# A change to a kernel

A Trainium2 kernel in raw Bass. Each change is traced through the code before it is run; then its result is given, and at the end why.

## The inputs

The reference program's inputs, by name, type and shape:

~~~text
L0_attn_x: float32 [1, 2048, 128]
L0_attn_W_disp: float32 [128, 256]
L0_attn_W_val: float32 [128, 128]
L0_attn_rel_pos_emb: float32 [64, 16]
L0_attn_W_strain: float32 [16, 16]
L0_attn_W_pos: float32 [16, 16]
L0_attn_W_bond: float32 [16, 1]
L0_attn_W_dmg: float32 [16, 16]
L0_attn_b_dmg: float32 [16]
L0_attn_W_dmg_out: float32 [16, 1]
L0_attn_b_dmg_out: float32 [1]
L0_attn_W_cproj: float32 [128, 128]
L0_ffn_m1: float32 [128, 64]
L0_ffn_m2: float32 [64, 8, 64]
L0_ffn_mb: float32 [8, 64]
L0_ffn_w1: float32 [128, 8, 64]
L0_ffn_w2: float32 [64, 8, 128]
L0_ffn_b2: float32 [128]
L1_attn_in_proj_w: float32 [512, 128]
L1_attn_out_proj_w: float32 [128, 256]
L1_attn_conv_w_f: float32 [256, 4]
L1_attn_conv_b_f: float32 [256]
L1_attn_x_proj_w_f: float32 [40, 256]
L1_attn_dt_proj_w_f: float32 [256, 8]
L1_attn_dt_proj_b_f: float32 [256]
L1_attn_A_log_f: float32 [256, 16]
L1_attn_D_f: float32 [256]
L1_attn_conv_w_r: float32 [256, 4]
L1_attn_conv_b_r: float32 [256]
L1_attn_x_proj_w_r: float32 [40, 256]
L1_attn_dt_proj_w_r: float32 [256, 8]
L1_attn_dt_proj_b_r: float32 [256]
L1_attn_A_log_r: float32 [256, 16]
L1_attn_D_r: float32 [256]
L1_ffn_Wg: float32 [128, 128]
L1_ffn_bg: float32 [128]
L1_ffn_We: float32 [8, 128, 128]
L1_ffn_be: float32 [8, 128]
L2_attn_in_proj_w: float32 [384, 128]
L2_attn_in_proj_b: float32 [384]
L2_attn_out_proj_w: float32 [128, 128]
L2_attn_out_proj_b: float32 [128]
L2_attn_Qp_w: float32 [64, 128]
L2_attn_Qp_b: float32 [64]
L2_attn_Kp_w: float32 [64, 128]
L2_attn_Kp_b: float32 [64]
L2_attn_Vp_w: float32 [128, 128]
L2_attn_Vp_b: float32 [128]
L2_attn_lam: float32 []
L2_attn_ff1_w: float32 [512, 128]
L2_attn_ff1_b: float32 [512]
L2_attn_ff2_w: float32 [128, 512]
L2_attn_ff2_b: float32 [128]
L2_attn_ln1_g: float32 [128]
L2_attn_ln1_b: float32 [128]
L2_attn_ln2_g: float32 [128]
L2_attn_ln2_b: float32 [128]
L2_ffn_w1_w: float32 [512, 128]
L2_ffn_w1_s: float32 [512]
L2_ffn_w2_w: float32 [512, 128]
L2_ffn_w2_s: float32 [512]
L2_ffn_h1_w: float32 [512, 512]
L2_ffn_h1_s: float32 [512]
L2_ffn_h2_w: float32 [512, 512]
L2_ffn_h2_s: float32 [512]
L2_ffn_w3_w: float32 [128, 512]
L2_ffn_w3_s: float32 [128]
L3_attn_w_qkv: float32 [384, 128]
L3_attn_w_o: float32 [128, 128]
L3_ffn_w_gate: int32 [384, 128]
L3_ffn_w_up: int32 [384, 128]
L3_ffn_w_down: int32 [128, 384]
~~~

## The kernel

This version passes the check below. Parts that the changes do not touch are left out, as marked.

~~~python
from contextlib import ExitStack
import concourse.bass as bass
from concourse import mybir
P = 128
T = 2048
TB = T // P
C = 128
CH = 512
NCH = T // CH
F32 = mybir.dt.float32
BF16 = mybir.dt.bfloat16
I32 = mybir.dt.int32
# ... lines 13 to 18 left out
        self.eng, self.sem, self.n, self.base = eng, sem, 0, 0
# ... lines 20 to 34 left out
    def sem(self, name):
        return self.ctx.enter_context(self.nc.semaphore(f"{self.tag}_{name}"))
class Shared:
    pass
def setup_shared(nc, ctx, g, x_dram):
# ... lines 40 to 42 left out
    g.ident = r.sb("ident", [P, P])
# ... lines 44 to 47 left out
    g.ps = ctx.enter_context(nc.psum_tensor("ps", [P, 8 * CH], F32))
    g.x_loaded = [r.sem("x_loaded%d" % q) for q in range(NCH)]
    zeroed, ready = r.sem("ident_zeroed"), r.sem("consts_ready")
    with nc.Block() as block:
        @block.sync
        def _(sp):
            rows = x_dram.rearrange("a (b p) c -> p (a b) c", p=P)
            for q in range(NCH):
                sp.dma_start(g.X[:, 4 * q:4 * q + 4, :], rows[:, 4 * q:4 * q + 4, :]).then_inc(g.x_loaded[q], 16)
        @block.gpsimd
        def _(pool):
            pool.memset(g.ident[:, :], 0.0).then_inc(zeroed, 1)
            pool.wait_ge(zeroed, 1)
            pool.affine_select(out=g.ident[:, :], in_=g.ident[:, :], compare_op=ALU.not_equal, fill=1.0,
                               base=0, pattern=[[-1, P]], channel_multiplier=1).then_inc(ready, 1)
        @block.vector
        def _(dve):
            dve.memset(g.ones[:, :], 1.0).then_inc(ready, 1)
            dve.memset(g.eps[:, :], 1.0e-5).then_inc(ready, 1)
def keep_clock(pe, g, at, count):
    for _ in range(count):
        pe.matmul(g.ps[:, at:at + P], g.ident[:, :], g.ident[:, :], start=True, stop=True)
class Statistics:
    def __init__(self, g, sem, bn=None, mv=None):
        self.bn, self.mv = g.bn if bn is None else bn, g.mv if mv is None else mv
        self.sem, self.n = sem, 0
# ... lines 74 to 78 left out
    def gather(self, eng, blocks):
        eng.wait_ge(self.sem, self.n)
        for b in blocks:
            ins = eng.bn_aggr(self.mv[:, b, :], self.bn[:, b, :])
        return ins
def layernorm_transpose(nc, g, tag, load=None, src=None, affine=None, natural=None, transposed=True, known=False):
    src = g.X if src is None else src
    with ExitStack() as ctx:
# ... lines 87 to 94 left out
        steps, var_ready, std_ready = r.sem("steps"), r.sem("var_ready"), r.sem("std_ready")
# ... lines 96 to 99 left out
        with nc.Block() as block:
            @block.sync
            def _(sp):
                if load is not None:
                    n = load(sp, loads)
                    sp.wait_ge(loads, 16 * n)
            @block.vector
            def _(dve):
# ... lines 108 to 116 left out
                dve.nop().then_inc(var_ready, 1)
# ... lines 118 to 129 left out
                if not plain:
# ... lines 131 to 133 left out
                    dve.tensor_tensor(xn[:, :, :], xn[:, :, :], affine[1].unsqueeze(1).broadcast_to([P, TB, C]), ALU.add).then_inc(norm_ready, TB // 2)
# ... lines 135 to 138 left out
            def _(act):
                act.wait_ge(var_ready, 1)
                act.activation(sd[:, :], ve[:, :], ACT.Sqrt).then_inc(std_ready, 1)
                act.wait_ge(scale_ready, 1)
                for b in range(1, TB, 2):
                    act.activation(xn[:, b, :], src[:, b, :], ACT.Identity, bias=nm[:, b:b + 1], scale=rs[:, b:b + 1]).then_inc(norm_act, 1)
                for q in range(0, NCH if transposed else 0, 2):
                    act.wait_ge(tr_ready, q + 1)
                    act.copy(g.hT[:, q * CH:(q + 1) * CH], g.ps[:, q * CH:(q + 1) * CH]).then_inc(ht_ready, 1)
            @block.tensor
            def _(pe):
                if transposed and load is not None and tag != "ln0":
                    keep_clock(pe, g, 7 * CH, 20)
                for b in range(TB if transposed else 0):
                    pe.wait_ge(norm_ready if b % 2 == 0 or affine is not None else norm_act, b // 2 + 1 if affine is None else TB // 2)
                    last = pe.transpose(g.ps[:, b * P:(b + 1) * P], xn[:, b, :], g.ident[:, :])
                    if b % 4 == 3:
                        last.then_inc(tr_ready, 1)
# ... lines 157 to 181 left out
class LayerNorm:
    def __init__(self, nc, g, ctx, tag, load, first_bank, known=False):
        r = Room(nc, ctx, tag)
        self.g, self.load, self.at = g, load, first_bank * CH
# ... lines 186 to 190 left out
        self.steps, self.var_ready, self.std_ready, self.scale_ready = r.sem("steps"), r.sem("var_ready"), r.sem("std_ready"), r.sem("scale_ready")
# ... lines 192 to 209 left out
    def copy(self, eng, fn, q):
        eng.wait_ge(self.turned, q + 1)
        fn(self.g.hT[:, q * CH:(q + 1) * CH], self.g.ps[:, self.at + q * CH:self.at + (q + 1) * CH]).then_inc(self.copied[q % 2], 1)
# ... lines 213 to 222 left out
        step = Steps(dve, self.steps)
# ... lines 224 to 249 left out
def bond_attention(nc, g, I):
# ... lines 251 to 256 left out
    TPG = 8
    TPP = GPP * TPG
# ... lines 259 to 263 left out
    with ExitStack() as ctx:
# ... lines 265 to 281 left out
        with ExitStack() as ctx2:
            r2 = Room(nc, ctx2, "l0w")
# ... lines 284 to 313 left out
            sel, zr, head_mask = r2.sem("mask_steps"), r2.sem("zeroed"), r2.sem("head_mask_ready")
            built, tr_ps, tr_sb = r2.sem("blocks_built"), r2.sem("wd_transposed"), r2.sem("wdT_copied")
            comb, pos_ps = r2.sem("weights_combined"), r2.sem("pos_in_psum")
            ln = LayerNorm(nc, g, ctx2, "ln0", load, 4)
            with nc.Block() as block:
                @block.sync
                def _(sp):
                    ln.sync(sp)
                    sp.wait_ge(zr, 1)
                    for par in range(2):
                        for b in range(4):
                            sp.dma_start(band[par, b], zero[:, :]).then_inc(band_zeroed, 16)
# ... lines 326 to 339 left out
                def _(act):
                    ln.scalar(act)
# ... lines 342 to 358 left out
                def _(dve):
# ... lines 360 to 365 left out
                    def combine():
# ... lines 367 to 372 left out
                        dve.tensor_copy(wposr[:, :, :], wpos[:, :].unsqueeze(1).broadcast_to([BD, HH, BD])).then_inc(built, 1)
# ... lines 374 to 422 left out
        def place(s):
            p, rest = divmod(s, TPP)
            dg, rest = divmod(rest, TPG)
            k, n = divmod(rest, 4)
            return p, p // 2, p % 2, dg, k, n
# ... lines 428 to 431 left out
        with nc.Block() as block:
# ... lines 433 to 558 left out
            def _(dve):
# ... lines 560 to 607 left out
                def normalise(p):
# ... lines 609 to 615 left out
                    dve.tensor_tensor(O[:, :, hf * W:(hf + 1) * W].rearrange("p b (h e) -> p b h e", e=HS), vp[:, :, :, 0:HS],
                                      rs[:, :, :].unsqueeze(3).broadcast_to([P, 4, HH, HS]), ALU.mult).then_inc(o_done, 1)
# ... lines 618 to 665 left out
                def late_normalise(h):
# ... lines 667 to 672 left out
                    dve.tensor_tensor(O[:, bs, W:2 * W].rearrange("p b (h e) -> p b h e", e=HS), vp[:, :, :, 0:HS],
                                      rs[:, bs, :].unsqueeze(3).broadcast_to([P, 2, HH, HS]), ALU.mult).then_inc(o_done, 1)
# ... lines 675 to 703 left out
            def _(pool):
                for s in range(NT):
                    p, q, hf, dg, k, n = place(s)
                    if s % TPG in D_AT:
                        continue
                    out, _, i = slot(s)
                    if s % TPP == 0:
                        pool.wait_ge(atb_ready, p + 1)
                    if i >= NP_:
                        pool.wait_ge(reduced, (i - NP_) // NP_ * TPG + i % NP_ + 1)
                    pool.tensor_tensor(out, window(s), atb[:, p % 2, :].unsqueeze(1).broadcast_to([P, 4, CH]),
                                       ALU.subtract).then_inc(diff_pool, 1)
# ... lines 716 to 783 left out
def masked_ffn(nc, g, I):
# ... lines 785 to 787 left out
    with ExitStack() as ctx:
# ... lines 789 to 796 left out
        def load(sp, s):
# ... lines 798 to 802 left out
            sp.dma_start(b2[:, :], I["L0_ffn_b2"].rearrange("(a c) -> a c", a=1).broadcast_to([P, C])).then_inc(s, 16)
# ... lines 804 to 811 left out
        lr_ps, lr_sb, const, steps = r.sem("lr_in_psum"), r.sem("lr_copied"), r.sem("const_ready"), r.sem("steps")
# ... lines 813 to 815 left out
        with nc.Block() as block:
            @block.gpsimd
            def _(pool):
                pool.iota(pri[:, :], [[-1, D2]], base=D2, channel_multiplier=0, allow_small_or_imprecise_dtypes=True).then_inc(const, 1)
                pool.tensor_tensor(g.X[:, :, :], g.X[:, :, :], b2[:, :].unsqueeze(1).broadcast_to([P, TB, C]), ALU.add).then_inc(xb, 1)
                pool.wait_ge(const, 2)
                for b in range(TB):
                    pool.wait_ge(hot, b + 1)
                    if b >= 2:
                        pool.wait_ge(act_ready, b - 1)
                    pool.tensor_tensor(pr[:, b % 2, :].rearrange("p (x y) -> p x y", x=D1), eq[:, b % 2, :].rearrange("p (x y) -> p x y", x=D1),
                                       pri[:, :].unsqueeze(1).broadcast_to([P, D1, D2]), ALU.mult).then_inc(tied, 1)
# ... lines 828 to 878 left out
            def _(act):
                for q in range(NCH):
                    act.wait_ge(lr_ps, q + 1)
                    act.copy(lr[0:DL, q * CH:(q + 1) * CH], g.ps[0:DL, (4 + q) * CH:(5 + q) * CH]).then_inc(lr_sb, 1)
                for b in range(TB + 1):
                    if b < TB:
# ... lines 885 to 887 left out
                        act.copy(midT[:, b % 2, :], g.ps[:, (4 + b % 2) * CH:(5 + b % 2) * CH]).then_inc(mt, 1)
                    if b:
                        act.wait_ge(yps, b)
                        act.copy(g.X[:, b - 1, :], g.ps[:, (6 + (b - 1) % 2) * CH:(6 + (b - 1) % 2) * CH + C]).then_inc(xad, 1)
            @block.vector
            def _(dve):
                step = Steps(dve, steps)
                dve.memset(lr[DL:DL + 1, :], 1.0).then_inc(const, 1)
                grp = lambda ap: ap.rearrange("p (x y) -> p x y", x=D1)
                def mask(b):
# ... lines 898 to 902 left out
                    ins = dve.tensor_tensor(grp(eq[:, b % 2, :]), lg, mx[:, b % 2, :].unsqueeze(2).broadcast_to([P, D1, D2]), ALU.is_equal)
                    step(ins)
                    dve.nop().then_inc(hot, 1)
                    dve.nop().then_inc(eqd, 1)
                def pick(b):
# ... lines 908 to 910 left out
                    step(dve.tensor_tensor(grp(eq[:, b % 2, :]), p3, px[:, b % 2, :].unsqueeze(2).broadcast_to([P, D1, D2]), ALU.is_equal))
# ... lines 912 to 921 left out
def mamba(nc, g, I):
    DI, NS, KW, R = 256, 16, 4, 8
    HV = DI // P
    DIRS = ("f", "r")
    PADT = KW - 1
    NB = 2 * NS
    with ExitStack() as ctx:
        r = Room(nc, ctx, "l1a")
        win = r.sb("win", [C, 2 * DI])
# ... lines 931 to 936 left out
        Al = r.sb("A", [P, 2, HV, NS])
        Dp = r.sb("D", [P, 2, HV])
        xc = r.sb("xc", [P, 2, HV, T])
        dt = r.sb("dt", [P, 2, HV, T])
        dtx = r.sb("dtx", [P, 2, HV, T])
        U = r.sb("U", [P, HV, T])
        bcd = nc.dram_tensor("l1a_bc", [2, NB, T], F32, kind="Internal").ap()
        def load(sp, s):
# ... lines 945 to 949 left out
            ld(win[:, :], I["L1_attn_in_proj_wT"])
            ld(wout[:, :, :], I["L1_attn_out_proj_wT"].rearrange("(h p) c -> p h c", p=P))
            for i, d in enumerate(DIRS):
# ... lines 953 to 960 left out
                ld(Dp[:, i, :], I[f"L1_attn_D_{d}"].rearrange("(h p) -> p h", p=P))
            return n
        layernorm_transpose(nc, g, "ln2", load)
        TH = T // 2
        NBS = 3
        Bs = r.sb("Bs", [P, NBS, TH])
        b_loaded = [r.sem("b_loaded%d" % k) for k in range(NBS)]
        sz = xc[:, 0, :, :]
        with ExitStack() as ctx1:
            r1 = Room(nc, ctx1, "l1p")
            xi = r1.sb("xi", [P, HV, PADT + T + PADT])
            ef = r1.sb("e", [P, HV, T])
            u = r1.sb("u", [P, HV, T])
            wxT = r1.sb("wxT", [R, 2, HV, P])
            wv = r1.sb("wv", [P, 2, HV, DI])
            bc = [dt[0:NB, 1, 0, :], dt[0:NB, 1, 1, :]]
            e = [ef[:, :, :], xi[:, :, 0:T]]
            xps, xcp, convd, sil = r1.sem("x_in_psum"), r1.sem("x_copied"), r1.sem("conv_done"), r1.sem("silu_done")
            wtr, wtc, wvp, wvc = r1.sem("wx_transposed"), r1.sem("wxT_copied"), r1.sem("wv_in_psum"), r1.sem("wv_copied")
# ... lines 980 to 986 stand in the diff
                @block.sync
                def _(sp):
                    for i in range(2):
                        sp.wait_ge(bccp, i + 1)
                        sp.dma_start(bcd[i], bc[i]).then_inc(stored[i], 16)
                        sp.wait_ge(stored[i], 16)
# ... lines 993 to 998 stand in the diff
                        for q in range(NCH):
                            mm = pe.matmul(g.ps[:, h * T + q * CH:h * T + (q + 1) * CH], win[:, h * P:(h + 1) * P],
                                           g.hT[:, q * CH:(q + 1) * CH], start=True, stop=True)
                        mm.then_inc(xps, 1)
                    pe.wait_ge(xcp, 2)
                    for i in range(2):
                        for k in range(HV):
                            n = HV * i + k
                            mm = pe.transpose(g.ps[0:R, n * P:(n + 1) * P], wx[:, i, k, NB:], g.ident[:, :])
# ... lines 1008 to 1015 left out
                    def v_half(i, h, k):
                        for q in range(NCH):
                            mm = pe.matmul(g.ps[:, v_at(i, h) + q * CH:v_at(i, h) + (q + 1) * CH], wv[:, i, k, h * P:(h + 1) * P],
                                           xc[:, i, k, q * CH:(q + 1) * CH], start=(k == 0), stop=(k == HV - 1))
                        return mm
                    def rows(i):
                        for q in range(NCH):
                            for k in range(HV):
                                mm = pe.matmul(g.ps[0:NB, i * T + q * CH:i * T + (q + 1) * CH], wx[:, i, k, 0:NB], xc[:, i, k, q * CH:(q + 1) * CH],
                                               start=(k == 0), stop=(k == HV - 1))
                        mm.then_inc(bcps, 1)
                    def z_rows(h):
                        for q in range(NCH):
                            mm = pe.matmul(g.ps[:, h * T + q * CH:h * T + (q + 1) * CH], win[:, DI + h * P:DI + (h + 1) * P],
                                           g.hT[:, q * CH:(q + 1) * CH], start=True, stop=True)
                        mm.then_inc(zps, 1)
                    for k in range(HV):
                        pe.wait_ge(sil, k + 1)
# ... lines 1034 to 1039 left out
                    pe.wait_ge(sil, 2 * HV)
# ... lines 1041 to 1055 left out
                def _(act):
                    act.activation(Al[:, :, :, :], Al[:, :, :, :], ACT.Exp).then_inc(aready, 1)
                    for h in range(HV):
                        act.wait_ge(xps, h + 1)
                        act.copy(xi[:, h, PADT:PADT + T], g.ps[:, h * T:(h + 1) * T]).then_inc(xcp, 1)
                    act.wait_ge(wtr, 1)
                    act.copy(wxT[:, :, :, :].rearrange("r i k p -> r (i k p)"), g.ps[0:R, 0:CH]).then_inc(wtc, 1)
                    act.wait_ge(wvp, 1)
                    act.copy(wv[:, :, :, :].rearrange("p i k d -> p (i k d)"), g.ps[:, CH:3 * CH]).then_inc(wvc, 1)
                    def silu(n):
                        act.wait_ge(convd, n + 1)
                        act.activation(xc[:, n // HV, n % HV, :], xc[:, n // HV, n % HV, :], ACT.Silu).then_inc(sil, 1)
                    def copy_rows(i):
                        act.wait_ge(bcps, i + 1)
                        act.copy(bc[i], g.ps[0:NB, i * T:(i + 1) * T]).then_inc(bccp, 1)
                    def split(n):
                        i, h = divmod(n, HV)
# ... lines 1073 to 1078 left out
                    def exps(n):
                        i, h = divmod(n, HV)
                        act.wait_ge(vcp, n + 1)
                        act.activation(e[i][:, h, :], e[i][:, h, :], ACT.Exp, scale=-1.0).then_inc(ed, 1)
                    def logs(n):
                        i, h = divmod(n, HV)
# ... lines 1085 to 1106 left out
                    for h in range(HV):
                        act.wait_ge(zps, h + 1)
                        act.wait_ge(dtd, HV)
                        act.wait_ge(skipd, HV)
                        act.activation(sz[:, h, :], g.ps[:, h * T:(h + 1) * T], ACT.Silu)
                @block.vector
                def _(dve):
                    step = Steps(dve, steps)
# ... lines 1115 to 1118 left out
                    def conv(n):
                        i, h = divmod(n, HV)
                        dve.wait_ge(xcp, h + 1)
                        at = [(k if i == 0 else 2 * PADT - k) for k in range(KW)]
                        step(dve.tensor_scalar(xc[:, i, h, :], xi[:, h, at[0]:at[0] + T], cw[:, i, h, 0:1], cb[:, i, h:h + 1], ALU.mult, ALU.add))
                        for k in range(1, KW):
                            ins = dve.scalar_tensor_tensor(xc[:, i, h, :], xi[:, h, at[k]:at[k] + T], cw[:, i, h, k:k + 1], xc[:, i, h, :],
                                                           ALU.mult, ALU.add)
# ... lines 1127 to 1140 stand in the diff
                        if i:
                            dve.wait_ge(ld_, h + 1)
                        dve.tensor_scalar(u[:, h, :], e[i][:, h, :], 1.0, None, ALU.add).then_inc(ud, 1)
                    def softplus(n):
                        i, h = divmod(n, HV)
                        dve.wait_ge(ud, n + 1)
                        dve.wait_ge(ld_, n + 1)
                        step(dve.scalar_tensor_tensor(u[:, h, :], u[:, h, :], 1.0, e[i][:, h, :], ALU.subtract, ALU.subtract))
                        step(dve.tensor_tensor(dt[:, i, h, :], dt[:, i, h, :], u[:, h, :], ALU.subtract))
                        dve.wait_ge(relud, n + 1)
                        step(dve.tensor_tensor(dt[:, i, h, :], dtx[:, i, h, :], dt[:, i, h, :], ALU.add))
                    def times_x(n):
                        i, h = divmod(n, HV)
# ... lines 1154 to 1161 stand in the diff
                    times_x(0)
                    softplus(1)
                    one_more(2)
                    one_more(3)
                    times_x(1)
                    softplus(2)
# ... lines 1168 to 1170 left out
        NG = 4
        SPG = NS * HV
        M = NG * SPG
        NCS, NDB, NHC = 4, 5, 4
        EVERY, LAG = 3, 2
        with ExitStack() as ctx2:
            r2 = Room(nc, ctx2, "l1s")
            Cs = r2.sb("Cs", [P, NCS, TH])
            db = r2.sb("dBx", [P, NDB, TH])
            hc = r2.sb("hc", [P, NHC, TH])
            state = r2.sb("state", [P, 2, SPG])
            hs = r2.sb("h_for_pool", [P, 2, TH])
# ... lines 1183 to 1189 stand in the diff
                n, h = divmod(rest, HV)
                i, half = ((0, 0), (0, 1), (1, 1), (1, 0))[gr]
                return gr, i, half, n, h
            def hpair(m):
# ... lines 1194 to 1199 stand in the diff
                if m - pool_turns(m):
                    eng.wait_ge(weighed, m - pool_turns(m))
                if pool_turns(m):
                    eng.wait_ge(weighed_pool, pool_turns(m))
            with nc.Block() as block:
                @block.sync
                def _(sp):
                    for k in range(M // HV):
                        gr, i, half, n, h = place(HV * k)
                        at = slice(half * TH, (half + 1) * TH)
                        if k >= NBS:
                            sp.wait_ge(dbd, HV * (k - NBS + 1))
                            sp.dma_start(Bs[:, k % NBS, :], bcd[i, n, at].unsqueeze(0).broadcast_to([P, TH])).then_inc(b_loaded[k % NBS], 16)
                        if k >= NCS:
                            wait_weighed(sp, HV * (k - NCS + 1))
                        sp.dma_start(Cs[:, k % NCS, :], bcd[i, NS + n, at].unsqueeze(0).broadcast_to([P, TH])).then_inc(c_loaded[k % NCS], 16)
                @block.gpsimd
                def _(pool):
                    def spread(m):
                        gr, i, half, n, h = place(m)
                        k = m // HV
                        pool.wait_ge(b_loaded[k % NBS], 16 * (k // NBS + 1))
                        if m >= NDB:
                            pool.wait_ge(scd, m - NDB + 1)
                        pool.tensor_tensor(db[:, m % NDB, :], dtx[:, i, h, half * TH:(half + 1) * TH], Bs[:, k % NBS, :],
                                           ALU.mult).then_inc(dbd, 1)
                    def weigh(m):
                        k = m // HV
                        pool.wait_ge(c_loaded[k % NCS], 16 * (k // NCS + 1))
                        pool.wait_ge(scd, m + 1)
                        if m >= NHC:
                            pool.wait_ge(accd, m - NHC + 1)
                        pool.tensor_tensor(hc[:, m % NHC, :], hs[:, m // EVERY % 2, :], Cs[:, k % NCS, :], ALU.mult).then_inc(weighed_pool, 1)
                    for m in range(M + LAG):
                        if m < M:
                            spread(m)
                        if m >= LAG and on_pool(m - LAG):
                            weigh(m - LAG)
                @block.scalar
                def _(act):
                    for m in range(M):
                        gr, i, half, n, h = place(m)
                        if m >= 2 and on_pool(m - 2):
# ... lines 1243 to 1263 stand in the diff
                            mm = pe.matmul(g.ps[:, (b + 8) % 16 * C:((b + 8) % 16 + 1) * C], U[:, h, b * P:(b + 1) * P], wout[:, h, :],
                                           start=(h == 0), stop=(h == HV - 1))
                        mm.then_inc(yps, 1)
                    pe.wait_ge(weighed, M - pool_turns(M))
                    pe.wait_ge(weighed_pool, pool_turns(M))
                    pe.wait_ge(gated, HV)
                    for b in range(TB // 2, TB):
                        out(b)
                    pe.wait_ge(gated, 2 * HV)
                    for b in range(TB // 2):
# ... lines 1274 to 1280 stand in the diff
                        first = 0.0 if gr % 2 == 0 else state[:, i, n * HV + h:n * HV + h + 1]
                        dve.wait_ge(dad, m + 1)
                        dve.wait_ge(dbd, m + 1)
                        if gr % 2:
# ... lines 1285 to 1320 stand in the diff
                        dve.tensor_tensor(g.X[:, 4 * q:4 * q + 4, :], g.X[:, 4 * q:4 * q + 4, :],
                                          g.ps[:, o:o + CH].rearrange("p (b c) -> p b c", c=C), ALU.add).then_inc(xad, 1)
def gated_experts(nc, g, I):
    E = 8
    ROUND = 12582912.0
    with ExitStack() as ctx:
        r = Room(nc, ctx, "l1f")
# ... lines 1328 to 1332 left out
        def load(sp, s):
            sp.dma_start(wg[:, :], I["L1_ffn_Wg"]).then_inc(s, 16)
            sp.dma_start(bg[:, :, :], I["L1_ffn_bg"].rearrange("(a b c) -> a b c", a=1, b=1).broadcast_to([1, 4, C])).then_inc(s, 16)
# ... lines 1336 to 1353 left out
        const, steps, lps, expd, hot = r.sem("const_ready"), r.sem("steps"), r.sem("logits_in_psum"), r.sem("exp_done"), r.sem("expert_known")
        otr, ocp, zps, bps, bcp = r.sem("onehot_transposed"), r.sem("onehot_copied"), r.sem("z_in_psum"), r.sem("bias_in_psum"), r.sem("bias_copied")
# ... lines 1356 to 1362 left out
        with nc.Block() as block:
            @block.sync
            def _(sp):
                ln.sync(sp)
            @block.gpsimd
            def _(pool):
                psteps_ = Steps(pool, psteps)
                pool.iota(pri[:, :], [[-1, C]], base=C, channel_multiplier=0, allow_small_or_imprecise_dtypes=True).then_inc(const, 1)
                for b in range(TB):
                    pool.wait_ge(yd, b + 1)
                    pool.wait_ge(bcp, b // 4 + 1)
                    pool.wait_ge(probd, b // 4 + 1)
                    psteps_(pool.tensor_tensor(o[:, b % 2, :], acc[:, b // 4 % 2, b % 4, :], y[:, b % 4, :], ALU.add))
                    psteps_(pool.tensor_scalar(o[:, b % 2, :], o[:, b % 2, :], 0.0, pr[:, b:b + 1], ALU.max, ALU.mult))
                    pool.tensor_tensor(g.X[:, b, :], g.X[:, b, :], o[:, b % 2, :], ALU.add).then_inc(xad, 1)
            @block.tensor
            def _(pe):
# ... lines 1380 to 1391 left out
                def experts(b):
# ... lines 1393 to 1400 left out
                    mm.then_inc(zps, 1)
                def transposes(q):
# ... lines 1403 to 1405 left out
                    for b in range(4):
                        mm = pe.transpose(g.ps[0:E, 2 * CH + b * P:2 * CH + (b + 1) * P], oh[:, 4 * q + b, :], g.ident[:, :])
# ... lines 1408 to 1430 left out
            def _(act):
# ... lines 1432 to 1438 left out
                def onehot_copy(q):
# ... lines 1440 to 1442 left out
                    act.copy(ohT[:, q % 2, :], g.ps[0:E, 2 * CH:3 * CH]).then_inc(ocp, 1)
                def bias_copy(q):
# ... lines 1445 to 1447 left out
                    act.copy(acc[:, q % 2, :, :].rearrange("p b c -> p (b c)"), g.ps[:, 3 * CH:4 * CH]).then_inc(bcp, 1)
                def mask(b):
                    act.wait_ge(zps, b + 1)
# ... lines 1451 to 1463 left out
            def _(dve):
# ... lines 1465 to 1493 left out
                def choose(b):
                    k = b % 2
                    if k == 0:
                        dve.wait_ge(zps, b + 1)
                        dve.tensor_tensor(z[:, 0, :, :], g.ps[:, z_at(b):z_at(b) + 2 * CH].rearrange("p (e f) -> p e f", e=E),
                                          oh[:, b, :].unsqueeze(2).broadcast_to([P, E, C]), ALU.mult).then_inc(zrd[0], 1)
# ... lines 1500 to 1527 left out
def head_prepare(nc, g, ctx, tag, wqkv, bias, q_scale, k_scale, early):
# ... lines 1529 to 1546 left out
    def stack_q(sp, hg, qc, sem, guard=True):
# ... lines 1548 to 1554 left out
    def stack_k(sp, hg, slot, sem, cols=slice(0, T)):
# ... lines 1556 to 1572 left out
    with ExitStack() as ctx1:
        r1 = Room(nc, ctx1, tag + "p")
# ... lines 1575 to 1587 left out
        qps, qcp, steps, split = r1.sem("qk_in_psum"), r1.sem("qk_copied"), r1.sem("steps"), r1.sem("split")
        k_stored, q_stored = [r1.sem("k_stored0"), r1.sem("k_stored1")], [r1.sem("q_stored0"), r1.sem("q_stored1")]
        vps, vcp, onesd, ones_in = r1.sem("v_in_psum"), r1.sem("v_copied"), r1.sem("ones_ready"), r1.sem("ones_stacked")
        squared, selr, nps, kmd = r1.sem("squared"), r1.sem("head_rows"), r1.sem("norms_in_psum"), r1.sem("kmax_done")
        krow, krd, kcol, kcd = r1.sem("kmax_in_row"), r1.sem("kmax_row_ready"), r1.sem("kmax_in_column"), r1.sem("kmax_column_ready")
        und, umd, urow, flagged = r1.sem("guard_done"), r1.sem("guard_max_done"), r1.sem("guard_max_in_row"), r1.sem("flag_ready")
        gsplit, gstored = r1.sem("guard_split"), r1.sem("guard_stored")
        sps, mxd, tr, split2, mst = r1.sem("scores_in_psum"), r1.sem("max_done"), r1.sem("max_transposed"), r1.sem("max_split"), r1.sem("max_stored")
        gstk = r1.sem("group_stacked")
# ... lines 1597 to 1617 left out
        with nc.Block() as block:
            @block.gpsimd
            def _(pool):
                pool.memset(sel[:, :], 1.0).then_inc(selr, 1)
                pool.wait_ge(selr, 1)
                pool.affine_select(out=sel[:, :], in_=sel[:, :], compare_op=ALU.is_ge, fill=0.0, base=0, pattern=[[-HS, 2 * NH]],
                                   channel_multiplier=1).then_inc(selr, 1)
                pool.wait_ge(selr, 2)
                pool.affine_select(out=sel[:, :], in_=sel[:, :], compare_op=ALU.is_ge, fill=0.0, base=HS - 1, pattern=[[HS, 2 * NH]],
                                   channel_multiplier=-1).then_inc(selr, 1)
                pool.memset(onesb[:, :], 1.0).then_inc(onesd, 1)
                pool.memset(Va[:, :, :, HS:HS + 1], 1.0)
            @block.tensor
            def _(pe):
# ... lines 1632 to 1644 left out
                pe.matmul(g.ps[0:1, 0:P], km[:, 0:1], g.ident[:, :], start=True, stop=True).then_inc(krow, 1)
# ... lines 1646 to 1653 left out
                pe.matmul(g.ps[0:1, 0:P], km[:, 2:3], g.ident[:, :], start=True, stop=True).then_inc(urow, 1)
# ... lines 1655 to 1710 left out
            def _(dve):
# ... lines 1712 to 1724 left out
                dve.tensor_copy(kr[:, 1:5, :], kr[:, 0:1, :].broadcast_to([1, NCH, 2 * NH])).then_inc(krd, 1)
# ... lines 1726 to 1741 left out
                else:
                    dve.wait_ge(vps, 1)
                    dve.tensor_tensor(Va[:, :, :, 0:HS], g.ps[:, T:2 * T].rearrange("p (b h e) -> p b h e", b=TB, e=HS),
                                      bias[2].rearrange("p (h e) -> p h e", e=HS).unsqueeze(1).broadcast_to([P, TB, NH, HS]), ALU.add).then_inc(vcp, 1)
# ... lines 1746 to 1763 left out
            def _(sp):
                sp.wait_ge(onesd, 1)
                sp.dma_start(Ks[PR:KR, :, :, :].rearrange("p s h t -> p (s h) t"),
                             onesb[:, :].unsqueeze(1).broadcast_to([3, 2 * 4 * NCH, CH])).then_inc(ones_in, 16)
# ... lines 1768 to 1879 left out
def head_attention(nc, g, tag, wqkv, bias, q_scale, k_scale, out_scale, OT):
    with ExitStack() as ctx:
# ... lines 1882 to 1893 left out
        steps, azero, kept, back = r3.sem("steps"), r3.sem("acc_zeroed"), r3.sem("sums_stored"), [r3.sem("sums_loaded0"), r3.sem("sums_loaded1")]
# ... lines 1895 to 1906 left out
        with nc.Block() as block:
# ... lines 1908 to 1959 left out
            def _(sp):
                hd.stack_first(sp)
                hd.stack_second(sp)
                for seg in range(NSEG):
# ... lines 1964 to 1975 left out
                    sp.dma_start(den[rows, qc, :], sums[hg * 4:hg * 4 + 4, HS:HS + 1, cols].broadcast_to([4, HS, QC])).then_inc(back[seg % 2], 16)
            @block.scalar
            def _(act):
                for m in range(NBLK):
                    seg, kt = divmod(m, ABLK)
                    for j in range(4):
                        turn = act_turn(m, j)
                        act.wait_ge(sps, turn + 1)
                        if j == 0 and m >= 2:
                            s2, k2 = divmod(m - 2, ABLK)
                            act.wait_ge(pvd[1], s2 * TB + k2 + 1 + (k2 > VECTOR_AT))
                        act.activation(pT[:, (4 * m + j) % NPT, :], g.ps[:, slot(turn)], ACT.Exp).then_inc(expd, 1)
# ... lines 1988 to 2029 left out
    at, lo, hi, w, d, st, mv, Z, sd, u, v, ok, cut, need, junk = R.at, R.lo, R.hi, R.w, R.d, R.st, R.mv, R.Z, R.sd, R.u, R.v, R.ok, R.cut, R.need, R.rest
# ... lines 2031 to 2070 left out
        for end, sign in ((lo, 1.0), (hi, -1.0)):
# ... lines 2072 to 2080 left out
def find_rest(dve, step, E, R, found, found_high, kept, drain):
    rest, top, place, drop, cut, need = R.rest, R.top, R.place, R.drop, R.cut, R.need
# ... lines 2083 to 2134 left out
def dual_attention(nc, g, I):
    R, DFF = 64, 512
# ... lines 2137 to 2139 left out
    with ExitStack() as ctx:
# ... lines 2141 to 2146 left out
        with ExitStack() as ctxh:
# ... lines 2148 to 2159 left out
            def load(sp, s):
                sp.dma_start(w[:, :, :].rearrange("c i o -> c (i o)"), I["L2_attn_in_proj_wT"]).then_inc(s, 16)
                sp.dma_start(bqk[:, :], I["L2_attn_in_proj_b"][0:2 * C].rearrange("(i p) -> p i", p=P), allow_slow_non_contiguous=True).then_inc(s, 16)
                sp.dma_start(bv[:, :], I["L2_attn_in_proj_b"][2 * C:3 * C].rearrange("(a c) -> a c", a=1).broadcast_to([P, C])).then_inc(s, 16)
# ... lines 2164 to 2167 left out
                sp.dma_start(lam[:, 0:1], I["L2_attn_lam"].rearrange("(p a) -> p a", a=1).broadcast_to([P, 1]), allow_slow_non_contiguous=True).then_inc(s, 16)
                n = 8
                for i, nm in enumerate(("out_proj_b", "Vp_b", "ff2_b", "ln1_g", "ln1_b", "ln2_g", "ln2_b")):
                    sp.dma_start(rows[:, i, :], I["L2_attn_" + nm].rearrange("(a c) -> a c", a=1).broadcast_to([P, C])).then_inc(s, 16)
# ... lines 2172 to 2181 left out
                def _(dve):
                    dve.tensor_scalar(bqk[:, 0:1], bqk[:, 0:1], QS, None, ALU.mult).then_inc(prep, 1)
                    dve.tensor_scalar(bp[:, 0:1], bp[:, 0:1], R ** -0.5, None, ALU.mult)
                    dve.tensor_scalar(lam[:, 1:2], lam[:, 0:1], -1.0, None, ALU.mult).then_inc(prep, 1)
                    dve.wait_ge(sig, 1)
                    dve.tensor_scalar(rows[:, 0, :], rows[:, 0, :], sc[:, 0:1], None, ALU.mult).then_inc(brow, 1)
                @block.scalar
                def _(act):
                    act.wait_ge(prep, 2)
                    act.activation(sc[:, :], lam[:, :], ACT.Sigmoid).then_inc(sig, 1)
# ... lines 2192 to 2205 left out
            for half in range(2):
                blocks = range(half * HB, (half + 1) * HB)
                with ExitStack() as ctx2:
                    r2 = Room(nc, ctx2, f"l2q{half}")
# ... lines 2210 to 2213 left out
                    qps, vps, vcp = r2.sem("qk_in_psum"), r2.sem("v_in_psum"), r2.sem("v_copied")
                    qcp, kcp = r2.sem("q_and_even_k_copied"), r2.sem("odd_k_copied")
                    sps, hmx, mxd, exd, vst = r2.sem("scores_in_psum"), r2.sem("half_max_done"), r2.sem("max_done"), r2.sem("exp_done"), r2.sem("v_stored")
                    with nc.Block() as block:
                        @block.gpsimd
                        def _(pool):
                            if half == 0:
                                pool.tensor_tensor(dense[:, :, :], dense[:, :, :], rows[:, 0, :].unsqueeze(1).broadcast_to([P, TB, C]), ALU.add)
# ... lines 2222 to 2273 left out
                        def _(dve):
# ... lines 2275 to 2277 left out
                            if half == 0:
                                dve.wait_ge(vps, 1)
                                dve.tensor_tensor(V[:, :, :], g.ps[:, 0:T].rearrange("p (b c) -> p b c", c=C),
                                                  rows[:, 1, :].unsqueeze(1).broadcast_to([P, TB, C]), ALU.add).then_inc(vcp, 1)
# ... lines 2282 to 2290 left out
                        def _(sp):
                            if half == 0:
                                sp.wait_ge(vcp, 1)
                                sp.dma_start(vdram, V[:, :, :]).then_inc(vst, 16)
                                hd.stack_first(sp)
                                sp.wait_ge(vst, 16)
                with ExitStack() as ctx34:
                    r34 = Room(nc, ctx34, f"l2r{half}")
                    S.rest = r34.sb("rest", [P, 2, T])
                    vin = r34.sem("v_loaded")
                    with ExitStack() as ctx3:
                        r3 = Room(nc, ctx3, f"l2x{half}")
                        pT = r3.sb("pT", [P, NPT, QC])
                        S.at, S.lo, S.hi, S.w, S.d = [r3.sb(nm, [P, 2, HB]) for nm in ("at", "lo", "hi", "width", "move")]
# ... lines 2305 to 2307 left out
                        steps, fsteps, gsteps, kept, found = r3.sem("steps"), r3.sem("fast_steps"), r3.sem("general_steps"), r3.sem("rows_kept"), r3.sem("rest_found")
# ... lines 2309 to 2311 left out
                        with nc.Block() as block:
                            @block.tensor
                            def _(pe):
                                head_segments(pe, g, hd, pT, hps, expd, accr, pvd, first, first + HSEG)
                            @block.scalar
                            def _(act):
                                head_exps(act, g, pT, hps, expd, pvd, first, first + HSEG)
                            @block.sync
                            def _(sp):
# ... lines 2321 to 2338 left out
                                sp.dma_start(S.rest[:, 0, :], vdram.rearrange("p b c -> p (b c)")).then_inc(vin, 16)
                                sums_out(3)
                            @block.vector
                            def _(dve):
# ... lines 2343 to 2360 left out
                                with dve.Else():
                                    find_rest(dve, Steps(dve, fsteps), E, S, found, found_high, kept, drain)
                                drain(3)
                            @block.gpsimd
                            def _(pool):
                                pool.wait_ge(flagged, 1)
                                flag = pool.value_load(general[0:1, half:half + 1], min_val=0, max_val=1)
                                with pool.If(flag < 1):
                                    for b in range(HB):
                                        pool.wait_ge(found, b + 1)
                                        pool.tensor_tensor(E[:, b, 0:T // 2], E[:, b, 0:T // 2], S.rest[:, b % 2, 0:T // 2], ALU.subtract).then_inc(kept, 1)
                                        pool.wait_ge(found_high, b + 1)
                                        pool.tensor_tensor(E[:, b, T // 2:T], E[:, b, T // 2:T], S.rest[:, b % 2, T // 2:T], ALU.subtract).then_inc(kept, 1)
                    with ExitStack() as ctx4:
# ... lines 2375 to 2382 left out
                        summed, steps, fin = r4.sem("rows_summed"), r4.sem("steps"), r4.sem("sparse_done")
# ... lines 2384 to 2386 left out
                        with nc.Block() as block:
                            @block.sync
                            def _(sp):
                                if half == 0:
                                    hd.stack_next(sp, HSEG - 1)
                                else:
                                    sp.wait_ge(kept_o, 64 * NSEG)
                                    sp.dma_start(OT[:, :], hd.sums[:, 0:HS, :]).then_inc(oin, 16)
                                    sp.dma_start(den[:, :], hd.sums[:, HS:HS + 1, :].broadcast_to([NH, HS, T])).then_inc(oin, 16)
# ... lines 2396 to 2431 left out
                            def _(act):
                                def sums_copy(q):
                                    act.wait_ge(ops, TB * (q + 1))
                                    act.copy(sT[:, q, :], g.ps[:, (4 + q) * CH:(5 + q) * CH]).then_inc(ocp, 1)
                                for q in range(HQ):
                                    for kt in range(TB):
# ... lines 2438 to 2441 left out
                                        act.copy(pW[:, n % NW, :], g.ps[:, (n % 4) * CH:(n % 4 + 1) * CH]).then_inc(pcp, 1)
# ... lines 2443 to 2492 left out
        with ExitStack() as ctx4:
# ... lines 2494 to 2496 left out
            loaded, steps = r4.sem("ff_loaded"), r4.sem("steps")
# ... lines 2498 to 2505 left out
            with nc.Block() as block:
                @block.sync
                def _(sp):
                    load_ff(sp, loaded)
# ... lines 2510 to 2557 left out
                def _(pool):
                    pool.wait_ge(turned, NCH)
                    pool.tensor_tensor(x1[:, :, :], x1[:, :, :], rows[:, 2, :].unsqueeze(1).broadcast_to([P, TB, C]), ALU.add).then_inc(add, 1)
                    pool.tensor_tensor(g.X[:, :, :], g.X[:, :, :], rows[:, 6, :].unsqueeze(1).broadcast_to([P, TB, C]), ALU.add).then_inc(xb, 1)
                @block.vector
                def _(dve):
                    step = Steps(dve, steps)
                    def copy(q):
                        dve.wait_ge(turned, q + 1)
                        dve.tensor_copy(g.hT[:, q * CH:(q + 1) * CH], g.ps[:, T + q * CH:T + (q + 1) * CH]).then_inc(ht_dve, 1)
# ... lines 2568 to 2603 left out
def ternary_ffn(nc, g, I):
    H = 512
    K = H // P
    with ExitStack() as ctx:
# ... lines 2608 to 2632 left out
        zps, gel = r.sem("hidden_in_psum"), r.sem("gelu_done")
# ... lines 2634 to 2637 left out
            def _(sp):
                ln.sync(sp)
# ... lines 2640 to 2743 left out
            def _(sp):
                ln.sync(sp)
# ... lines 2746 to 2772 left out
            def _(act):
                ln.scalar(act)
                for n in range(N1):
                    act.wait_ge(gps, n + 1)
                    if n >= 2:
                        act.wait_ge(had, n - 1)
                    act.activation(sl[:, n % 2, :], g.ps[:, (n % 2) * CH:(n % 2 + 1) * CH], ACT.Silu).then_inc(sid, 1)
# ... lines 2780 to 2795 left out
    S = T
# ... lines 2797 to 2811 left out
            def _(pe):
                for b in range(TB):
                    pe.matmul(g.ps[:, T + b * P:T + (b + 1) * P], OT[:, b * P:(b + 1) * P], wo[:, :], start=True, stop=True).then_inc(yps, 1)
            @block.vector
            def _(dve):
                for q in range(NCH):
                    dve.wait_ge(yps, 4 * q + 4)
                    dve.tensor_tensor(g.X[:, 4 * q:4 * q + 4, :], g.X[:, 4 * q:4 * q + 4, :],
                                      g.ps[:, T + q * CH:T + (q + 1) * CH].rearrange("p (b c) -> p b c", c=C), ALU.add).then_inc(xad, 1)
# ... lines 2821 to 2826 left out
            def _(sp):
                sp.dma_start(out.rearrange("a (b p) c -> p (a b) c", p=P), g.X[:, :, :]).then_inc(stored, 16)
                sp.wait_ge(stored, 16)
# ... lines 2830 to 2834 left out
        def _(pool):
            pool.sem_clear(range(min(used), max(used) + 1))
def build_program(nc, I, out, layers=LAYERS):
# ... lines 2838 to 2869 left out
    I = {k[3:]: nc.dram_tensor(k, a.shape, mybir.dt.from_np(a.dtype), kind="ExternalInput").ap() for k, a in arrays.items()}
# ... lines 2871 to 2874 left out
~~~

## The check

Each version is built for the chip and then run in the instruction-level simulator with its race detector on. The run must end, and the outputs must be finite and agree with the reference within bounds. A version can fail by a data race, a semaphore race, a deadlock, NaN or inf, wrong values, a read of memory that it has not written, or a refusal by the build. The simulator fills memory that was never written with NaN and refuses most reads of bytes that still belong to an earlier tile.

## Change 1, to the kernel above

~~~diff
--- before.py
+++ after.py
@@ -980,7 +980,7 @@
             bcps, bccp, vps, vcp = r1.sem("bc_in_psum"), r1.sem("bc_copied"), r1.sem("v_in_psum"), r1.sem("v_copied")
             ed, ud, ld_, steps, relud, dtd = r1.sem("exp_done"), r1.sem("u_done"), r1.sem("ln_done"), r1.sem("steps"), r1.sem("relu_done"), r1.sem("dt_done")
             aready, stored = r1.sem("a_exp"), [r1.sem("bc_stored0"), r1.sem("bc_stored1")]
-            skipd, zps = r1.sem("skip_done"), r1.sem("z_in_psum")
+            skipd, zps, diag = r1.sem("skip_done"), r1.sem("z_in_psum"), r1.sem("skip_weights_ready")
             def v_at(i, h):
                 return (h if i == 0 else 1 - h) * T
             with nc.Block() as block:
@@ -993,6 +993,11 @@
                         if i == 0:
                             for k in range(NBS):
                                 sp.dma_start(Bs[:, k, :], bcd[0, k, 0:TH].unsqueeze(0).broadcast_to([P, TH])).then_inc(b_loaded[k], 16)
+                @block.gpsimd
+                def _(pool):
+                    pool.wait_ge(xps, HV)
+                    for h in range(HV):
+                        pool.tensor_tensor(win[:, h * P:(h + 1) * P], g.ident[:, :], Dp[:, 1, h:h + 1].broadcast_to([P, P]), ALU.mult).then_inc(diag, 1)
                 @block.tensor
                 def _(pe):
                     for h in range(HV):
@@ -1127,14 +1132,9 @@
                             if k < KW - 1:
                                 step(ins)
                         ins.then_inc(convd, 1)
-                    def skip(n):
-                        i, h = divmod(n, HV)
-                        dve.wait_ge(sil, n + 1)
-                        if i == 0:
-                            dve.tensor_scalar(U[:, h, :], xc[:, 0, h, :], Dp[:, 0, h:h + 1], None, ALU.mult).then_inc(skipd, 1)
-                        else:
-                            dve.wait_ge(skipd, h + 1)
-                            dve.scalar_tensor_tensor(U[:, h, :], xc[:, 1, h, :], Dp[:, 1, h:h + 1], U[:, h, :], ALU.mult, ALU.add).then_inc(skipd, 1)
+                    def skip(h):
+                        dve.wait_ge(sil, h + 1)
+                        dve.tensor_scalar(U[:, h, :], xc[:, 0, h, :], Dp[:, 0, h:h + 1], None, ALU.mult).then_inc(skipd, 1)
                     def one_more(n):
                         i, h = divmod(n, HV)
                         dve.wait_ge(ed, n + 1)
@@ -1154,8 +1154,8 @@
                         dve.tensor_tensor(dtx[:, i, h, :], dt[:, i, h, :], xc[:, i, h, :], ALU.mult).then_inc(dtd, 1)
                     for n in range(2 * HV):
                         conv(n)
-                    for n in range(2 * HV):
-                        skip(n)
+                    for h in range(HV):
+                        skip(h)
                     one_more(0)
                     one_more(1)
                     softplus(0)
@@ -1183,7 +1183,7 @@
             c_loaded = [r2.sem("c_loaded%d" % k) for k in range(NCS)]
             dad, dbd, scd, saved = r2.sem("dA_done"), r2.sem("dBx_done"), r2.sem("scan_done"), r2.sem("state_saved")
             weighed, weighed_pool = r2.sem("weighed"), r2.sem("weighed_by_pool")
-            accd, y_read, s1 = r2.sem("accumulated"), r2.sem("y_read"), r2.sem("steps")
+            accd, y_read = r2.sem("accumulated"), r2.sem("y_read")
             gated, yps, xad = r2.sem("gated"), r2.sem("y_in_psum"), r2.sem("x_added")
             def place(m):
                 gr, rest = divmod(m, SPG)
@@ -1194,6 +1194,14 @@
                 return g.ps[:, m % 2 * TH:(m % 2 + 1) * TH]
             def on_pool(m):
                 return m % EVERY == EVERY - 1
+            def last_of(m):
+                gr, i, half, n, h = place(m)
+                to = hs[:, m // EVERY % 2, :] if on_pool(m) else hpair(m)
+                end = 0 if i else TH - 1
+                return state[:, i, n * HV + h:n * HV + h + 1], to[:, end:end + 1]
+            def saved_up_to(m):
+                gr, rest = divmod(m, SPG)
+                return (gr + 1) // 2 * SPG + (rest + 1 if gr % 2 == 0 else 0)
             def pool_turns(m):
                 return m // EVERY
             def wait_weighed(eng, m):
@@ -1243,21 +1251,41 @@
                             act.wait_ge(scd, m - 1)
                         elif m >= 2:
                             act.wait_ge(weighed, m - 1 - pool_turns(m - 1))
+                        if m >= 2 and place(m - 2)[0] % 2 == 0:
+                            act.wait_ge(scd, m - 1)
+                            act.copy(*last_of(m - 2)).then_inc(saved, 1)
+                            act.wait_ge(saved, saved_up_to(m - 2))
                         act.activation(hpair(m), dt[:, i, h, half * TH:(half + 1) * TH], ACT.Exp,
                                        scale=Al[:, i, h, n:n + 1]).then_inc(dad, 1)
+                        if m == SPG + 3:
+                            for k in range(HV):
+                                act.wait_ge(accd, SPG - HV + k + 1)
+                                act.copy(U[:, k, 0:TH], g.ps[:, (4 + 2 * k) * CH:(6 + 2 * k) * CH]).then_inc(y_read, 1)
                 @block.tensor
                 def _(pe):
+                    def seed(gr, half, h):
+                        for q in range(2):
+                            at = slice(half * TH + q * CH, half * TH + (q + 1) * CH)
+                            y = g.ps[:, (4 + 2 * h + q) * CH:(5 + 2 * h + q) * CH]
+                            if gr != 2:
+                                pe.matmul(y, g.ident[:, :], U[:, h, at], start=True, stop=False)
+                            if gr >= 2:
+                                pe.matmul(y, win[:, h * P:(h + 1) * P], xc[:, 1, h, at], start=False, stop=False)
                     for m in range(M):
                         gr, i, half, n, h = place(m)
                         if on_pool(m):
                             pe.wait_ge(weighed_pool, pool_turns(m + 1))
                         else:
                             pe.wait_ge(weighed, m + 1 - pool_turns(m + 1))
-                        if n == 0 and gr:
-                            pe.wait_ge(y_read, HV * (gr - 1) + h + 1)
+                        if n == 0:
+                            if gr == 1:
+                                pe.wait_ge(y_read, h + 1)
+                            if gr == 3:
+                                pe.wait_ge(gated, h + 1)
+                            seed(gr, half, h)
                         for q in range(2):
                             mm = pe.matmul(g.ps[:, (4 + 2 * h + q) * CH:(5 + 2 * h + q) * CH], g.ident[:, :],
-                                           hc[:, m % NHC, q * CH:(q + 1) * CH], start=(n == 0), stop=(n == NS - 1))
+                                           hc[:, m % NHC, q * CH:(q + 1) * CH], start=False, stop=(n == NS - 1 and gr != 1))
                         mm.then_inc(accd, 1)
                     def out(b):
                         for h in range(HV):
@@ -1274,7 +1302,6 @@
                         out(b)
                 @block.vector
                 def _(dve):
-                    step = Steps(dve, s1)
                     def scan(m):
                         gr, i, half, n, h = place(m)
                         view = slice(None, None, -1) if i else slice(None)
@@ -1285,36 +1312,30 @@
                             dve.wait_ge(saved, gr // 2 * SPG + m % SPG + 1)
                         if on_pool(m) and m >= 2 * EVERY:
                             dve.wait_ge(weighed_pool, pool_turns(m) - 1)
+                            dve.wait_ge(saved, saved_up_to(m - 2 * EVERY))
                         to = hs[:, m // EVERY % 2, :] if on_pool(m) else hpair(m)
                         dve.tensor_tensor_scan(to[:, view], hpair(m)[:, view], db[:, m % NDB, view], first,
                                                ALU.mult, ALU.add).then_inc(scd, 1)
-                        dve.wait_ge(scd, m + 1)
-                        if gr % 2 == 0:
-                            end = 0 if i else TH - 1
-                            dve.tensor_copy(state[:, i, n * HV + h:n * HV + h + 1], to[:, end:end + 1]).then_inc(saved, 1)
                     def weigh(m):
                         k = m // HV
+                        dve.wait_ge(scd, m + 1)
                         dve.wait_ge(c_loaded[k % NCS], 16 * (k // NCS + 1))
                         if m >= NHC:
                             dve.wait_ge(accd, m - NHC + 1)
                         dve.tensor_tensor(hc[:, m % NHC, :], hpair(m), Cs[:, k % NCS, :], ALU.mult).then_inc(weighed, 1)
-                    def gather(gr):
+                    def gate(gr):
                         _, i, half, _, _ = place(gr * SPG)
                         at = slice(half * TH, (half + 1) * TH)
                         for h in range(HV):
-                            y = g.ps[:, (4 + 2 * h) * CH:(6 + 2 * h) * CH]
                             dve.wait_ge(accd, gr * SPG + SPG - HV + h + 1)
-                            step(dve.tensor_tensor(U[:, h, at], U[:, h, at], y, ALU.add))
-                            dve.nop().then_inc(y_read, 1)
-                            if i:
-                                dve.tensor_tensor(U[:, h, at], U[:, h, at], sz[:, h, at], ALU.mult).then_inc(gated, 1)
+                            dve.tensor_tensor(U[:, h, at], sz[:, h, at], g.ps[:, (4 + 2 * h) * CH:(6 + 2 * h) * CH], ALU.mult).then_inc(gated, 1)
                     for m in range(M):
                         scan(m)
                         if not on_pool(m):
                             weigh(m)
-                        if m % SPG == HV - 1 and m > SPG:
-                            gather(m // SPG - 1)
-                    gather(NG - 1)
+                        if m == 3 * SPG + HV - 1:
+                            gate(2)
+                    gate(3)
                     for q in (2, 3, 0, 1):
                         dve.wait_ge(yps, 4 * ((q + 2) % 4) + 4)
                         o = (q + 2) % 4 * CH
~~~

### Trace

1. Hunks in order.
- H1: new semaphore `diag`.
- H2: Pool block in l1p; after `xps >= 2` writes `win[:, 0:256]` = `ident` × `Dp[:,1,h]`, increments `diag`.
- H3, H4: `skip` keeps direction 0 only; `skipd` ends at 2, not 4.
- H5: `s1` removed.
- H6: helpers `last_of`, `saved_up_to`.
- H7 ACT: the state copy moves here (`saved`); at m=35 banks 4-7 are copied into `U[:, k, 0:TH]` (`y_read`).
- H7 PE: `seed` matmuls from `U`, `win`, `xc[:,1]` into banks 4-7; new start/stop flags and waits.
- H8: `step` removed from the scan's DVE.
- H9: `scd` wait moves into `weigh`; new `saved` wait; `gather` becomes `gate(2)`, `gate(3)`.
Constants: SPG=32, M=128, TH=1024, groups (i,half) = (0,0),(0,1),(1,1),(1,0).

2. H2. Does Pool overwrite `win` under a reader? The x matmuls read `win[:, h*P:(h+1)*P]`; `mm.then_inc(xps, 1)` sits on the last per h, and the Trainium skill, TensorE: Matmul & The Clock Gate, says matmuls finish in program order. `pool.wait_ge(xps, HV)` covers both. `z_rows` reads columns 256-511, disjoint. All operands are SBUF fp32. `diag` has no printed wait; the reader `seed` is in a later `nc.Block()`. What a block end does is not printed; the Pool block at l2q (`dense` add) carries no increment and feeds later blocks.

3. H3. `act.wait_ge(skipd, HV)` needs 2, reached by skip(0), skip(1), two of the readers of `xc[:,0]`, which `sz` overwrites. Other `skipd` waits may lie in lines 1168-1170, left out. `xc[:,1]` stays intact for `seed`: `sz = xc[:, 0]` only.

4. Counting `saved`. ACT copies at step m for m-2 in groups 0 and 2: m=2..33 gives 1..32, m=66..97 gives 33..64. `saved_up_to`: 0→1, 31→32, 40→32, 64→33, 95→64, 100→64. Matches. DVE for odd gr waits `gr // 2 * SPG + m % SPG + 1`: m=32→1, m=96→33, m=127→64. Each is produced earlier.

5. ACT copy against `hpair` and `hs`. m=2: waits `weighed >= 1`, `scd >= 1`, copies `hpair(0)[:, 1023]`, waits `saved >= 1`, then Exp overwrites `hpair(2)`, the same banks 0-1. Can the copy collide with `weigh(0)` reading those banks? `weighed >= 1` precedes it. For pool turn 2, copied at m=4: `scd >= 3`, copy reads `hs[:,0]`; Pool only reads it. The next write of `hs[:,0]` is scan(8), behind `saved_up_to(2)=3` and `weighed_pool >= 1`. Scan(95+6=101) waits 64. `state[:,0]` and `state[:,1]` are each written once, read after `saved`. Closed by those waits.

6. Moved `scd` wait. `weigh(m)` still waits `scd >= m+1` before reading `hpair(m)`. After a pool-turn scan(2) comes scan(3) with no `scd` wait: it touches banks 2-3, `db[:,3]`; scan(2) touched banks 0-1, `db[:,2]`, `hs[:,0]`. Disjoint.

7. Seed at gr 0. m=0: PE waits `weighed >= 1`, then identity × `U[:,0,0:1024]` with `start=True` into banks 4, 5, one bank per q; m=1 into banks 6, 7. `U` was written in the previous block. Accumulation follows with `start=False`, stop at n=15.

8. `y_read` at m=35. ACT waits `accd >= 31`, `32` (m=30 is h=0,n=15; m=31 is h=1), copies, `y_read` 1, 2. PE at m=32, 33 waits `y_read >= 1, 2` before `start=True`. Does it lock? ACT reaching step 35 needs `weighed >= 34-11 = 23`, i.e. weigh(33). weigh(33) needs `accd >= 30`, weigh(31) `accd >= 28`; Pool weigh(29) needs `accd >= 26`. PE at m=31 needs `weighed >= 22`... recount: `32 - pool_turns(32) = 32-10 = 22`, which is weigh(31) (non-pool m in 0..31: 32−10). m=32 is a pool turn (32%3=2), so weigh(33) is the 23rd. Consistent. `accd` reaches 32 without `y_read`. The ACT write to `U[:,k,0:TH]` follows the gr 0 seed read through `accd`. While ACT reads banks 6-7, PE may write only banks 4-5. No cycle, no collision.

9. gr 1 to gr 2. m=32 seeds `U[:,0,1024:2048]` with `start=True`; at n=15 `stop` is false. m=64 (gr 2, half 1) adds diag(D_r) × `xc[:,1,h,half 1]` with `start=False`, then the scans, stop at m=94, 95. The Trainium skill, PSUM — Partial Sum Buffer, says bits stay set until the next first matmul on that bank; none comes between. Both groups are half 1. Diagonal lhsT is symmetric: out[p] = D[p]·xc[p].

10. `gate(2)` at m=97. Waits `accd >= 95`, `96`; writes `U[:,h,half 1] = sz × PSUM`, one PSUM input. PE at m=96 waits `weighed >= 97-32 = 65` (weigh(96)), then `gated >= 1`. DVE needs weigh(97): `accd >= 94`, scan(97): `dad >= 98`, ACT step 97 waits `scd >= 96`. Gate needs PE past m=95: `weighed_pool >= 32`. Pool runs weigh(95) at loop index 97, after spread(97) (`scd >= 93`); weigh(95) needs `accd >= 92`. All reachable. The `U` write follows the gr 1 seed read via `accd`.

11. gr 3 seed. Identity × `U[:,h,0:1024]` (`start=True`), written by ACT at m=35 and ordered by PE's `y_read` waits at m=32, 33; then the D_r term. Sum = D_f·x + y_f + D_r·x_r + y_r, equal to the old `U`. `gate(3)` waits `accd >= 127, 128`, `gated` goes to 4.

12. Output matmuls. b=8..15 write columns 0..1023, banks 0-1, after `weighed`, `weighed_pool` and `gated >= 2`. `weighed >= 86` is weigh(127); last ACT copy from `hpair` is at step 97, before Exps that DVE waited on. b=0..7 write `(b+8)*128` = 1024..2047, banks 2-3, after `gated >= 4`. These read `U` halves 1 and 0 behind `gated` 2 and 4. Banks 4-7 are not written there.

13. Semaphore uniqueness. `saved` and `y_read` now have ACT as sole incrementer, `gated` DVE; the Trainium skill, PSUM — Partial Sum Buffer, gives ScalarE and VectorE queues as strict FIFO. The removed `dve.nop().then_inc(y_read, 1)` leaves waits for 1 and 2 only, both produced. No new SBUF.

14. Weighing. Every traced cross-engine access has a wait, the counts agree, no cycle appears and the arithmetic matches. The riskiest new access is the ACT copy out of `hpair(m-2)` just before the Exp overwrites it, closed by `act.wait_ge(saved, saved_up_to(m - 2))` and the `weighed` wait; next is the group held open across gr 1 and 2. Left-out lines in l1p remain unverified. The forecast is a pass.

Verdict before the run: it passes the check (chance of passing: 77 in 100).

### Result

The version passed the check. It also gave the right result on a Trainium2 chip.

## Why change 1 passed

A near version failed with a data race:

~~~text
PsumBankConflict: PSUM bank conflict (core 0): DVE READ(ps) and the earlier Activation READ(ps) both use PSUM bank 1, partitions 0-31, and nothing orders them: the earlier instruction is Activation instruction #408 and engine DVE is only synchronized with Activation instructions through #406.
Prior Instruction I-7386 : ACT TensorCopy wait:S[l1s_scan_done]>=1 out=[dt.float32@l1s_state_set:[[64, 128], [1, 1]]] in=[dt.float32@ps_set+1023:[[4096, 128], [1, 1]]]  update:S[l1s_state_saved]++1
[cut]
~~~

From that version to this one:

~~~diff
--- before.py
+++ after.py
@@ -1248,11 +1248,12 @@
                     for m in range(M):
                         gr, i, half, n, h = place(m)
-                        if m >= 2 and place(m - 2)[0] % 2 == 0:
-                            act.wait_ge(scd, m - 1)
-                            act.copy(*last_of(m - 2)).then_inc(saved, 1)
                         if m >= 2 and on_pool(m - 2):
                             act.wait_ge(scd, m - 1)
                         elif m >= 2:
                             act.wait_ge(weighed, m - 1 - pool_turns(m - 1))
+                        if m >= 2 and place(m - 2)[0] % 2 == 0:
+                            act.wait_ge(scd, m - 1)
+                            act.copy(*last_of(m - 2)).then_inc(saved, 1)
+                            act.wait_ge(saved, saved_up_to(m - 2))
                         act.activation(hpair(m), dt[:, i, h, half * TH:(half + 1) * TH], ACT.Exp,
                                        scale=Al[:, i, h, n:n + 1]).then_inc(dad, 1)
~~~

The change moves the state copy to ACT, so two engines now read the same `hpair` banks: `act.copy(*last_of(m - 2))` and DVE's `weigh`. The rule, from the Trainium skill, PSUM — Partial Sum Buffer: two engines on one bank and quadrant collide, reads against reads included. The message agrees.

In the near version the copy stood before the `weighed` wait, behind `scd` alone. At m=2 it waits `scan_done>=1` and reads `ps_set+1023`, the last column of `hpair(0)`; 1023 // 512 is bank 1. The DVE read is likely `weigh(0)`, which `scd >= 1` also releases, so nothing orders the two.

Here `act.wait_ge(weighed, m - 1 - pool_turns(m - 1))` comes first; at m=2 it asks for 1, so `weigh(0)` is complete. On pool turns the copy reads `hs` in SBUF, which Pool only reads. The added `act.wait_ge(saved, saved_up_to(m - 2))` finishes the copy before the Exp rewrites `hpair(m)`, and through `dad` before scan(m); the version without that wait alone is not run. The earlier kernel made this copy on DVE, the same engine as `weigh`, so no cross-engine pair existed. The chip run gave the right result.

The trace in hindsight. Step 5 decided it: it asked whether the copy collides with `weigh(0)` and closed on `weighed >= 1`, the order the near version lacked. One detail of step 12 is false: the copy at step 97 is `last_of(95)`, and 95 is a pool turn, so it reads `hs`; the last copy from `hpair` is at step 96. The conclusion of step 12 stands. Step 14 overstates when it says that every traced cross-engine access has a wait, since step 2 found none printed for `diag`. Step 2 rested on unprinted block-end behaviour and an analogy with passing code for the unwaited `diag`, as did step 7 for `U`; step 3 left possible `skipd` waits in left-out lines open. The pass settles these: the run ended and the detector reported no race. The agreeing values on the chip support step 9's group held open across gr 1 and 2.

To carry over. When a PSUM read moves from one engine to another, list the other engine's readers of that bank, not just its writers, and check that each is ordered against the moved read: for one that is to come first, the wait ordering them stands before the moved read in program order; for one that is to come later, the wait stands before that later reader.
